# A change to a kernel

A Trainium2 kernel in raw Bass. Each change is traced through the code before it is run; then its result is given, and at the end why.

## The inputs

From the reference program:

~~~python
kernel_name = 'mk_seq_preln_d1_jaxref_r8_355e80'
_drawn_inputs = setup_inputs
def setup_inputs(seed: int=0):
    np.random.seed(seed)
    _w = jnp.asarray
    def _L0_attn_setup():
        import jax, jax.numpy as jnp
        import numpy as np
        D_MODEL = 128
        N_HEADS = 16
        D_K = D_MODEL // N_HEADS
        IDX_HEADS = 4
        IDX_DIM = 64
        TOP_K = 64
        ROPE_BASE = 1250
        NEG_INF = -1e+30
        def _rope(x):
            b, s, h, d = x.shape
            inv_freq = 1.0 / ROPE_BASE ** (jnp.arange(0, d, 2, dtype=jnp.float32) / d)
            t = jnp.arange(s, dtype=jnp.float32)
            freqs = jnp.outer(t, inv_freq)
            cos = jnp.cos(freqs)[None, :, None, :]
            sin = jnp.sin(freqs)[None, :, None, :]
            x1, x2 = (x[..., ::2], x[..., 1::2])
            o1 = x1 * cos - x2 * sin
            o2 = x2 * cos + x1 * sin
            return jnp.stack([o1, o2], axis=-1).reshape(b, s, h, d).astype(x.dtype)
        key = jax.random.key(seed)
        ks = jax.random.split(key, 6)
        B, S, D = (2, 256, D_MODEL)
        sd = 1.0 / np.sqrt(D)
        return {'x': jax.random.normal(ks[0], (B, S, D), jnp.float32), 'qkv_w': jax.random.uniform(ks[1], (3 * D, D), jnp.float32, -sd, sd), 'wo_w': jax.random.uniform(ks[2], (D, D), jnp.float32, -sd, sd), 'iq_w': jax.random.uniform(ks[3], (IDX_HEADS * IDX_DIM, D), jnp.float32, -sd, sd), 'ik_w': jax.random.uniform(ks[4], (IDX_DIM, D), jnp.float32, -sd, sd), 'iw_w': jax.random.uniform(ks[5], (IDX_HEADS, D), jnp.float32, -sd, sd)}
    _L0_attn_in = _L0_attn_setup()
    def _L0_ffn_setup():
        import jax, jax.numpy as jnp
        import numpy as np
        N_EMBD = 128
        N_STATE = 512
        key = jax.random.key(seed)
        k_x, k_w1, k_b1, k_w2, k_b2 = jax.random.split(key, 5)
        x = jax.random.normal(k_x, (4, 256, N_EMBD), dtype=jnp.float32)
        w1 = jax.random.normal(k_w1, (N_EMBD, N_STATE), dtype=jnp.float32) * (1.0 / np.sqrt(N_EMBD))
        b1 = jax.random.normal(k_b1, (N_STATE,), dtype=jnp.float32) * 0.02
        w2 = jax.random.normal(k_w2, (N_STATE, N_EMBD), dtype=jnp.float32) * (1.0 / np.sqrt(N_STATE))
        b2 = jax.random.normal(k_b2, (N_EMBD,), dtype=jnp.float32) * 0.02
        return {'x': x, 'w1': w1, 'b1': b1, 'w2': w2, 'b2': b2}
    _L0_ffn_in = _L0_ffn_setup()
    _d = {'L0_attn_x': _L0_attn_in['x'], 'L0_attn_qkv_w': _L0_attn_in['qkv_w'], 'L0_attn_wo_w': _L0_attn_in['wo_w'], 'L0_attn_iq_w': _L0_attn_in['iq_w'], 'L0_attn_ik_w': _L0_attn_in['ik_w'], 'L0_attn_iw_w': _L0_attn_in['iw_w'], 'L0_ffn_w1': _L0_ffn_in['w1'], 'L0_ffn_b1': _L0_ffn_in['b1'], 'L0_ffn_w2': _L0_ffn_in['w2'], 'L0_ffn_b2': _L0_ffn_in['b2']}
    _x0 = _d['L0_attn_x']
    _d['L0_attn_x'] = jax.random.normal(jax.random.fold_in(jax.random.key(seed), 1), (4, 1024, 128), dtype=_x0.dtype)
    del _x0
    return _d
def setup_inputs(seed=0):
    import zlib
    import numpy as np
    out = dict(_drawn_inputs(seed))
    spreads = {}
    factors = {'L0_ffn_b1': 5.116, 'L0_ffn_b2': 3.331}
    for name, (base, spread) in spreads.items():
        noise = np.random.default_rng([zlib.crc32(name.encode()), seed]).standard_normal(out[name].shape)
        drawn = base * np.exp(spread * noise) if base else spread * noise
        out[name] = jnp.asarray(drawn.astype(out[name].dtype))
    for name, factor in factors.items():
        out[name] = (out[name] * factor).astype(out[name].dtype)
    return out
~~~

## The kernel

This version passes the check below. Parts that the changes do not touch are left out, as marked.

~~~python
from contextlib import ExitStack
import concourse.bass as bass
from concourse import mybir
F32 = mybir.dt.float32
BF16 = mybir.dt.bfloat16
ALU = mybir.AluOpType
ACT = mybir.ActivationFunctionType
AX = mybir.AxisListType
P = 128
BANK = 512
B, S, D = 4, 1024, 128
HEADS, DK = 16, 8
IH, ID = 4, 64
TOPK = 64
STATE = 512
HG, HL = 4, 4
TILES = S // P
GROUPS = S // BANK
PARTS = 3
KROWS = PARTS * PARTS * DK
KC = KROWS + PARTS
# ... lines 22 to 28 left out
STEPS = [(hg, g, j) for hg in range(HG) for g in range(GROUPS) for j in range(4 * g + 4)]
CHUNKS = [(i, c, min(BANK, P * (i + 1) - c), h)
          for i in range(TILES) for c in range(0, P * (i + 1), BANK) for h in range(IH)]
NSTEP, NCHUNK, NPAIR = len(STEPS), len(CHUNKS), 2 * len(STEPS)
assert NSTEP == NCHUNK == 48
NGRP = HG * GROUPS
HALF_CHUNKS = 16
GROUP_END = [k for k in range(NSTEP) if k + 1 == NSTEP or STEPS[k + 1][:2] != STEPS[k][:2]]
def span(k):
    _, g, j = STEPS[k]
    t0 = max(P * j, BANK * g)
    return t0, BANK * (g + 1) - t0
# ... lines 41 to 47 stand in the diff
COST_SUM = sum(PAIR_COST)
def windows(first, last):
    return [first + (last - first) * sum(PAIR_COST[:p]) / COST_SUM for p in range(PAIRS + 1)]
def chunk_times(start, lead):
    times = []
    for c, (i, _, _, _) in enumerate(CHUNKS):
        p = i // 2
        mine = [x for x, ch in enumerate(CHUNKS) if ch[0] // 2 == p]
# ... lines 56 to 61 stand in the diff
    start = windows(0.0, 0.93)
    chunks_at = [[] for _ in range(NSTEP)]
    for c, aim in enumerate(chunk_times(start, 0.02)):
        if aim >= 0.0:
# ... lines 66 to 72 stand in the diff
        events.setdefault((p, min(ROUNDS, r)), []).append((what, n))
    return chunks_at, events
SLOTS = 4
FIRST = 2
def plan_first():
    slots = SLOTS * (GROUPS * B - FIRST)
    start = windows(0.10, 0.85)
    chunks_at = [[] for _ in range(slots)]
    for c, aim in enumerate(chunk_times(start, 0.0)):
# ... lines 82 to 88 left out
CHUNKS_AT, EVENTS = plan_batch()
FIRST_CHUNKS, FIRST_ROUNDS = plan_first()
QK_DMAS = 3 + 5
INDEX_DMAS = 6 + 4
class Chain:
    def __init__(self, eng, sem):
        self.eng, self.sem, self.count = eng, sem, 0
# ... lines 96 to 98 left out
    def wait(self, behind=0):
        if self.count > behind:
            self.eng.wait_ge(self.sem, self.count - behind)
# ... lines 102 to 104 left out
    def step(self):
        self.count += 1
        self.eng.sem_inc(self.sem, 1)
        self.wait()
    def restart(self):
        self.count = 0
        self.eng.sem_clear(self.sem)
class Selection:
    def __init__(self, nc, ctx, iw_all):
        def sb(name, shape, dt):
            return ctx.enter_context(nc.sbuf_tensor(name, shape, dt))
        def sem(name):
            return ctx.enter_context(nc.semaphore(name))
# ... lines 118 to 125 left out
        self.hidden = sb("hidden", [P, TILES, S], BF16)
        self.dots_ps = ctx.enter_context(nc.psum_tensor("dots_ps", [P, 2, BANK], F32))
        self.s_iqk = [sem(f"index_operands_loaded{r}") for r in range(2)]
        self.s_dots = sem("dots_ready")
        self.s_relu = sem("relu_ready")
        self.s_relu_used = sem("relu_used")
        self.s_index = sem("index_ready")
        self.s_sel = sem("selected")
    def load(self, sp, t, b):
        for half in range(2):
            n = BANK * (half + 1)
            for combo, pair in enumerate(((0, 0), (1, 1), (0, 2))):
                for lo, part in enumerate(pair):
                    src = t["iq_parts"][b, part, :, :, BANK * half:BANK * (half + 1)]
                    sp.dma_start(self.iq_op[ID * lo:ID * lo + ID, half, combo],
                                 src.rearrange("h d t -> d h t")).then_inc(self.s_iqk[half], 16)
# ... lines 142 to 145 left out
    def dots(self, pe, n, c):
        i, c0, wd, h = CHUNKS[c]
        half = i // 4
        if c == 0:
            pe.wait_ge(self.s_iqk[0], 16 * INDEX_DMAS * n + 16 * INDEX_DMAS)
        if c == HALF_CHUNKS:
            pe.wait_ge(self.s_iqk[1], 16 * INDEX_DMAS * n + 16 * INDEX_DMAS)
        if c >= 2 or not isinstance(n, int):
            pe.wait_ge(self.s_relu, NCHUNK * n + c - 1)
        qc = slice(P * (i % 4), P * (i % 4) + P)
        for m, kc in enumerate((0, 0, 1)):
            last = self.nc.tensor.matmul(self.dots_ps[:, c % 2, 0:wd], self.iq_op[:, half, m, h, qc],
                                         self.ik_op[:, half, kc, c0:c0 + wd], start=(m == 0), stop=(m == 2))
        last.then_inc(self.s_dots, 1)
    def keep_positive(self, act, n, c):
        i, c0, wd, h = CHUNKS[c]
        act.wait_ge(self.s_dots, NCHUNK * n + c + 1)
        if c >= 4 or not isinstance(n, int):
            act.wait_ge(self.s_relu_used, NCHUNK * n + c - 3)
        self.nc.scalar.activation(self.relu[:, c % 4, 0:wd], self.dots_ps[:, c % 2, 0:wd],
                                  ACT.Relu).then_inc(self.s_relu, 1)
# ... lines 167 to 169 left out
    def combine(self, pool, chain, n, c):
        nc = self.nc
        i, c0, wd, h = CHUNKS[c]
        dst = self.index[:, i % RING, c0:c0 + wd]
        weight = self.iw_cur[:, i, h:h + 1]
        if h == 0 and c0 == 0 and (i >= RING or not isinstance(n, int)):
            pool.wait_ge(self.s_sel, TILES * n + i - RING + 1)
        pool.wait_ge(self.s_relu, NCHUNK * n + c + 1)
# ... lines 178 to 181 left out
        else:
            chain.link(nc.gpsimd.tensor_scalar(r, r, weight, 0.0, ALU.mult, ALU.add))
            pool.wait_ge(self.s_relu_used, NCHUNK * n + c)
# ... lines 185 to 222 left out
def project_and_select_first(nc, t, ident, identb, sel, v_all, iw_all, q_op, k_op, bound, s_init, s_qk):
    with ExitStack() as ctx:
        def sb(name, shape, dt):
            return ctx.enter_context(nc.sbuf_tensor(name, shape, dt))
# ... lines 227 to 422 left out
            def turned(n):
                if n >= 2:
                    act.wait_ge(s_mm, NPROD * (n - 1))
                act.wait_ge(s_t, n + 1)
                nc.scalar.copy(xT[:, n % 2], ps[:, 0]).then_inc(s_xT, 1)
# ... lines 428 to 475 left out
        def _(pool):
# ... lines 477 to 499 left out
            nc.gpsimd.memset(q_op[64:KC, 1], 0.0).then_inc(s_init, 1)
# ... lines 501 to 524 left out
        def _(pe):
# ... lines 526 to 529 left out
            def turn(n):
# ... lines 531 to 533 left out
                for j in range(NT):
                    last = nc.tensor.transpose(ps[:, 0, P * j:P * (j + 1)], xn[:, j], ident[:])
                last.then_inc(s_t, 1)
# ... lines 537 to 542 left out
            for n in range(NA):
# ... lines 544 to 559 left out
                for e in range(2):
                    for j in range(2):
                        tile = 2 * e + j
                        last = nc.tensor.matmul(ps[:, 1 + e, (P + IH) * j:(P + IH) * (j + 1)],
                                                xT[:, n % 2, P * tile:P * (tile + 1)],
                                                w[:, COL["v"]:COL["v"] + P + IH], start=True, stop=True)
                    last.then_inc(s_mm, 1)
                pe.wait_ge(s_rc, 2 * n + 2)
                pe.wait_ge(s_sq, 2 * n + 2)
                for m in range(2 * NT):
                    last = nc.tensor.matmul(ps[:, 3, HEADS * m:HEADS * (m + 1)],
                                            squares[:, m // NT, P * (m % NT):P * (m % NT + 1)], head_of[:],
                                            start=True, stop=True)
                last.then_inc(s_nm, 1)
# ... lines 574 to 581 left out
            for a in range(2):
                last = nc.tensor.transpose(ps[0:HEADS, 1, P * a:P * (a + 1)], peak2[:, a], ident[:])
            last.then_inc(s_pt, 1)
            pe.wait_ge(s_pk, 2)
            nc.tensor.matmul(ps[0:1, 2, 0:HEADS], peak_product[:], ident[0:HEADS, 0:HEADS], start=True,
                             stop=True).then_inc(s_hb, 1)
def attend_all(nc, t, ident, identb, sel, v_all, q_op, k_op, bound, s_qk, ffn):
    with ExitStack() as ctx:
        def sb(name, shape, dt):
# ... lines 591 to 596 stand in the diff
        probs = sb("probs", [P, PB, HL, BANK], F32)
# ... lines 598 to 613 stand in the diff
        s_hid = [sem("hidden_t_even_ready"), sem("hidden_t_odd_ready")]
        s_v = sem("values_placed")
        s_sc = sem("logits_ready")
        s_p = sem("probs_ready")
        s_pv = sem("pv_done")
        s_mask = sem("weights_masked")
        s_oc = sem("out_copied")
        s_ot = sem("out_turned")
        s_norm = sem("normalised")
        s_ms = sem("max_logits_ready")
        s_mt = sem("max_taken")
        s_mtop = sem("maxima_ready")
        s_mturn = sem("maxima_turned")
        s_neg = sem("neg_parts_ready")
        s_cl = sem("max_rows_loaded")
        s_st = sem("rows_stored")
        s_chv = sem("vector_chain")
        s_chp = sem("pool_chain")
# ... lines 632 to 658 stand in the diff
                    if hg == 2 and index:
                        next_index(b + 2)
            with sp.Fori(0, B - 2) as b:
                batch(b, True, True)
            batch(B - 2, True, False)
            ffn.load_weights(sp, t)
            sp.wait_ge(s_st, 16)
            for half in range(2):
                ffn.load_rows(sp, t, 0, half)
            batch(B - 1, False, False)
# ... lines 669 to 693 stand in the diff
                        nc.tensor.matmul(bank, q_op[0:KROWS, r, hl, P * i:P * (i + 1)],
                                         k_op[0:KROWS, r, hl, c0:c0 + wd], start=True, stop=False,
                                         skip_group_check=True)
                        for j in range(c0 // P, (c0 + wd) // P):
                            last = nc.tensor.matmul(bank[:, P * j - c0:P * j - c0 + P],
                                                    hidden_t[:, j, P * i:P * (i + 1)], identb[:],
# ... lines 700 to 712 stand in the diff
                    for e in range(2):
                        if 2 * p + e < hidden_heads:
                            nc.tensor.matmul(pair[:, e, 0:wd], identb[:], hidden_t[:, j, t0:t0 + wd],
                                             start=True, stop=False)
                    for e in range(2):
                        last = nc.tensor.matmul(pair[:, e, 0:wd], k_op[:, r, 2 * p + e, P * j:P * (j + 1)],
                                                q_op[:, r, 2 * p + e, t0:t0 + wd],
                                                start=(2 * p + e >= hidden_heads), stop=True)
                    last.then_inc(s_sc, 1)
            def weigh(b, k, masked=False):
                hg, g, j = STEPS[k]
                t0, wd = span(k)
                n = GROUPS * hg + g
                if k == 0:
                    pe.wait_ge(s_v, b + 1)
                if j == 0 and not (isinstance(b, int) and b == 0 and n == 0):
# ... lines 729 to 797 stand in the diff
                last_batch(B - 1, False)
        @block.scalar
        def _(act):
            def exponents(b, k, banks=2):
                t0, wd = span(k)
                act.wait_ge(s_pv, NSTEP * b + max(k - PB + 1, 0))
                for p in range(2):
                    act.wait_ge(s_sc, NPAIR * b + 2 * k + p + 1)
                    nc.scalar.activation(probs[:, k % PB, 2 * p:2 * p + 2, 0:wd],
                                         pair_banks[(2 * k + p) % banks][:, :, 0:wd],
                                         ACT.Exp, scale=LOGIT_SCALE).then_inc(s_p, 1)
            def copy_out(b, n):
# ... lines 810 to 842 stand in the diff
        def _(pool):
            chain = Chain(pool, s_chp)
            chain.link(nc.gpsimd.memset(v_op[:, :, :, DK:VW], 0.0))
            nc.gpsimd.memset(v_op[:, :, :, DK:DK + 1], 1.0).then_inc(s_fill, 1)
            pool.wait_ge(s_fill, 1)
            def place_values(b):
                pool.wait_ge(s_pv, NSTEP * b)
                nc.gpsimd.tensor_copy(v_op[:, :, :, 0:DK],
                                      v_all[:, bass.ds(TILES * b, TILES), :].rearrange("p j (h d) -> p j h d", h=HEADS)
                                      ).then_inc(s_v, 1)
            def store(b):
                pool.wait_ge(s_norm, NGRP * b + NGRP)
                pool.dma_start(t["rows"][b], rows_out[:]).then_inc(s_st, 16)
            with pool.Fori(0, B - 1) as b:
                place_values(b)
                sel.begin_combine(chain, b + 1)
                for c in range(NCHUNK):
                    sel.combine(pool, chain, b + 1, c)
                store(b)
            place_values(B - 1)
            store(B - 1)
        @block.vector
        def _(dve):
# ... lines 866 to 894 stand in the diff
                exact_chain.link(nc.vector.tensor_copy(neg_parts[:, 1], neg[:, 1]))
                nc.vector.tensor_tensor(neg_parts[:, 2], neg[:, 1], neg_parts[:, 1],
                                        ALU.subtract).then_inc(s_neg, 1)
            def normalise(b, n):
                hg, g = n // GROUPS, n % GROUPS
                dve.wait_ge(s_ot, NGRP * b + n + 1)
                if n == 0 and not (isinstance(b, int) and b == 0):
                    dve.wait_ge(s_st, 16 * b)
                src = ps_t[:].rearrange("p (c h v) -> p c h v", c=4, h=HL)
                chain.link(nc.vector.reciprocal(recip[:], src[:, :, :, DK]))
# ... lines 905 to 943 stand in the diff
FFN_DMAS = 5
class FinishInputs:
    def __init__(self, nc, ctx):
        def sb(name, shape):
            return ctx.enter_context(nc.sbuf_tensor(name, shape, F32))
# ... lines 949 to 958 left out
    def load_rows(self, sp, t, b, half):
        rows = t["rows"][b, :, self.NT * half:self.NT * (half + 1)]
        sp.dma_start(self.orow[:, half], rows).then_inc(self.s_x[half], 16)
        sp.dma_start(self.xs[:, half], t["x"][b, half]).then_inc(self.s_x[half], 16)
    def load_weights(self, sp, t):
        for dst, name in ((self.wo, "wo"), (self.w1, "w1"), (self.b1, "b1"), (self.w2, "w2"), (self.b2, "b2")):
            sp.dma_start(dst[:], t[name]).then_inc(self.s_w, 16)
def finish_all(nc, t, ident, ffn):
    with ExitStack() as ctx:
        def sb(name, shape, dt):
            return ctx.enter_context(nc.sbuf_tensor(name, shape, dt))
        def sem(name):
            return ctx.enter_context(nc.semaphore(name))
# ... lines 972 to 985 left out
        ps = ctx.enter_context(nc.psum_tensor("psf", [P, 8, BANK], F32))
# ... lines 987 to 989 left out
        s_x2 = sem("x2_ready")
# ... lines 991 to 998 left out
        s_y = sem("ffn_products")
        s_res = sem("result_ready")
        s_st = sem("result_stored")
        s_ch = sem("vector_chain_f")
# ... lines 1003 to 1019 stand in the diff
            def turn_attn(b, half):
                n = 2 * b + half
                pe.wait_ge(s_x[half], 32 * b + 32)
                pe.wait_ge(s_oT, n)
                for j in range(NT):
                    last = nc.tensor.transpose(ps[:, 0, P * j:P * (j + 1)], orow[:, half, j], ident[:])
                last.then_inc(s_ot, 1)
            def project(n):
                pe.wait_ge(s_x2, n)
                pe.wait_ge(s_oT, n + 1)
                for j in range(NT):
                    last = nc.tensor.matmul(ps[:, 1, P * j:P * (j + 1)], oT[:, P * j:P * (j + 1)], wo[:],
                                            start=True, stop=True)
                last.then_inc(s_pr, 1)
            def turn_xn(n):
                pe.wait_ge(s_xT, n)
                pe.wait_ge(s_xn, n + 1)
                for j in range(NT):
                    last = nc.tensor.transpose(ps[:, 2, P * j:P * (j + 1)], xn[:, j], ident[:])
                last.then_inc(s_t, 1)
            def batch(b, more):
                for half in range(2):
                    n = 2 * b + half
                    pe.wait_ge(s_g, NH * n)
                    pe.wait_ge(s_xT, n + 1)
# ... lines 1045 to 1056 stand in the diff
                        for m in range(NH):
# ... lines 1058 to 1063 stand in the diff
                project(half)
            turn_xn(0)
            with pe.Fori(0, B - 1) as b:
                batch(b, True)
            batch(B - 1, False)
        @block.scalar
        def _(act):
            def copy_attn(n):
                act.wait_ge(s_pr, n)
                act.wait_ge(s_ot, n + 1)
                nc.scalar.copy(oT[:], ps[:, 0]).then_inc(s_oT, 1)
            def copy_xn(n):
                act.wait_ge(s_h, NH * n)
                act.wait_ge(s_t, n + 1)
                nc.scalar.copy(xT[:], ps[:, 2]).then_inc(s_xT, 1)
            def batch(b, more):
                for half in range(2):
                    n = 2 * b + half
                    act.wait_ge(s_y, n)
# ... lines 1083 to 1090 stand in the diff
            copy_attn(0)
            copy_attn(1)
            copy_xn(0)
            with act.Fori(0, B - 1) as b:
                batch(b, True)
            batch(B - 1, False)
# ... lines 1097 to 1105 left out
        def _(dve):
            chain = Chain(dve, s_ch)
            def residual_and_norm(b, half):
# ... lines 1109 to 1113 left out
                nc.vector.tensor_tensor(x2[:, half].rearrange("p j d -> p (j d)"), ps[:, 1],
                                        xs[:, half].rearrange("p j d -> p (j d)"), ALU.add).then_inc(s_x2, 1)
                dve.wait_ge(s_x2, n + 1)
# ... lines 1117 to 1125 left out
                for j in range(NT):
                    last = nc.vector.tensor_scalar(xn[:, j], x2[:, half, j], mv[:, j, 0:1], rstd[:, j:j + 1],
                                                   ALU.subtract, ALU.mult)
                last.then_inc(s_xn, 1)
# ... lines 1130 to 1132 left out
            def batch(b, more):
                chain.restart()
                for half in range(2):
                    n = 2 * b + half
                    dve.wait_ge(s_y, n + 1)
                    dve.wait_ge(s_st, 32 * b)
                    nc.vector.tensor_tensor(res[:, half].rearrange("p j d -> p (j d)"), ps[:, 7],
                                            x2[:, half].rearrange("p j d -> p (j d)"), ALU.add).then_inc(s_res, 1)
                    if more:
                        residual_and_norm(b + 1, half)
# ... lines 1143 to 1148 left out
def build(nc, t):
    with ExitStack() as ctx:
        ident = ctx.enter_context(nc.sbuf_tensor("ident", [P, P], F32))
        ffn = FinishInputs(nc, ctx)
        with ExitStack() as inner:
            def sb(name, shape, dt):
                return inner.enter_context(nc.sbuf_tensor(name, shape, dt))
            identb = sb("identb", [P, P], BF16)
            v_all = sb("v_all", [P, B * TILES, P], F32)
            iw_all = sb("iw_all", [P, B * TILES, IH], F32)
            q_op = sb("q_op", [KC, 2, HL, S], BF16)
# ... lines 1160 to 1163 left out
            s_qk = [inner.enter_context(nc.semaphore(f"qk_loaded{r}")) for r in range(2)]
            sel = Selection(nc, inner, iw_all)
# ... lines 1166 to 1168 left out
def kernel(**inputs):
# ... lines 1170 to 1208 left out
    t["iq_parts"] = nc.dram_tensor("iq_parts", (B, PARTS, IH, ID, S), BF16, kind="Internal").ap()
    for name in ("q", "k", "ik"):
        rows = ID if name == "ik" else P
        t[name + "_parts"] = nc.dram_tensor(name + "_parts", (B, PARTS, rows, S), BF16, kind="Internal").ap()
# ... lines 1213 to 1218 left out
~~~

## The check

Each version is built for the chip and then run in the instruction-level simulator with its race detector on. The run must end, and the outputs must be finite and agree with the reference within bounds. A version can fail by a data race, a semaphore race, a deadlock, NaN or inf, wrong values, a read of memory that it has not written, or a refusal by the build. The simulator fills memory that was never written with NaN and refuses most reads of bytes that still belong to an earlier tile. The race detector takes semaphore waits and drains, with what follows from them, as order. Queue order serves between TensorE's matmuls and transposes, except in the row-tile case below; on another engine it does not order a compute instruction's write after an earlier compute instruction's read, whatever the distance. It also counts as data races, when nothing orders them, two engines on one PSUM bank and 32-partition quadrant, reads included; two matmuls from different row tiles of one tiling mode into one bank and quadrant; and two Pool instructions in which different Q7 cores both read or both write the same 16 partitions, the cores being counted from each operand's start partition. A wait on an engine's compute instruction covers its earlier compute instructions. Most reads of SBUF or PSUM bytes last written under another tensor's name are refused, padding included.

## Change 1, to the kernel above

~~~diff
--- before.py
+++ after.py
@@ -41,7 +41,7 @@
 ROUNDS = TOPK // 8
 PAIRS = TILES // 2
 PB = 3
-MASKED = slice(1, HL)
+UNMASKED = 1
 RING = 4
 EARLY = 2 * IH
 PAIR_COST = [2 * (2 * p + 1) + 3.0 for p in range(PAIRS)]
@@ -56,6 +56,13 @@
         share = (c - mine[0]) / len(mine)
         times.append(max(0.0, start[p - 1] - lead + (start[p] - start[p - 1]) * 0.85 * share) if p else -1.0)
     return times
+NTURN = 6
+NEXT_TURNS = {41: 0, 43: 1}
+TURNS = {0: (2, 3), 1: (4, 5)}
+EARLY_AT = {0: range(0, 3), 1: range(3, 6), 2: range(6, EARLY)}
+def turned_blocks(v):
+    g = int(v >= 2)
+    return [(j, max(4 * g, j), 4 * g + 4) for j in (2 * v - 4 * g, 2 * v - 4 * g + 1)]
 def plan_batch():
     wide = [span(k)[1] for k in range(NSTEP)]
     done = [sum(wide[:k + 1]) / sum(wide) for k in range(NSTEP)]
@@ -66,7 +73,8 @@
             chunks_at[next(k for k in range(NSTEP) if done[k] >= aim)].append(c)
     events = {}
     todo = [(done[k + 1] if k + 1 < NSTEP else 2.0, "norm", n) for n, k in enumerate(GROUP_END)]
-    todo += [(done[(NSTEP // HG) * hg - 2] if hg else -1.0, "max", hg) for hg in range(HG)]
+    todo += [(done[GROUP_END[n - 1] - 1] if n else -1.0, "max", n) for n in range(NGRP)]
+    todo += [(done[k], "turn", v) for k, v in NEXT_TURNS.items()]
     for when, what, n in sorted(todo):
         p = max([x for x in range(PAIRS) if start[x] <= when], default=0)
         r = int(ROUNDS * max(when - start[p], 0) / (start[p + 1] - start[p]))
@@ -591,6 +599,8 @@
             return ctx.enter_context(nc.sbuf_tensor(name, shape, dt))
         def sem(name):
             return ctx.enter_context(nc.semaphore(name))
+        NMAX = (TILES // GROUPS) * HL
+        NCL = 16 * PARTS * HL
         v_op = sb("v_op", [P, TILES, HEADS, VW], F32)
         hidden = sel.hidden
         hidden_t = sb("hidden_t", [P, TILES, S], BF16)
@@ -598,16 +608,20 @@
         out_t = sb("out_t", [P, 2, BANK], F32)
         recip = sb("recip", [P, 4, HL], F32)
         rows_out = sb("rows_out", [P, TILES, D], F32)
-        top = sb("top", [P, TILES * HL], F32)
-        neg = sb("neg", [TILES * HL, 3, P], F32)
-        neg_parts = sb("neg_parts", [TILES * HL, PARTS, P], BF16)
+        top = sb("top", [P, NMAX], F32)
+        neg = sb("neg", [NMAX, 3, P], F32)
+        neg_parts = sb("neg_parts", [NMAX, PARTS, P], BF16)
         ps_s = ctx.enter_context(nc.psum_tensor("ps_s", [P, 4, BANK], F32))
         ps_o = ctx.enter_context(nc.psum_tensor("ps_o", [P, BANK], F32))
         ps_d = sel.dots_ps
         ps_t = ctx.enter_context(nc.psum_tensor("ps_t", [P, BANK], F32))
         pair_banks = [ps_s[:, 0:2], ps_s[:, 2:4], ps_d[:, 0:2]]
-        turn_banks = [ps_t[:].bitcast(BF16), ps_d[:, 0].bitcast(BF16),
-                      ps_s[:, 2].bitcast(BF16), ps_s[:, 3].bitcast(BF16)]
+        turn_bank = ps_t[:].bitcast(BF16)
+        def turned(v, e):
+            blocks = turned_blocks(v)
+            j, lo, hi = blocks[e]
+            at = P * (blocks[0][2] - blocks[0][1]) if e else 0
+            return hidden_t[:, j, P * lo:P * hi], turn_bank[:, at:at + P * (hi - lo)]
         s_relu, s_sel = sel.s_relu, sel.s_sel
         s_fill = sem("value_operand_filled")
         s_turned = sem("selection_turned")
@@ -632,27 +646,29 @@
         s_cht = sem("selection_chain")
         s_chm = sem("maxima_chain")
         block = ctx.enter_context(nc.Block())
-        NMAX = TILES * HL
         @block.sync
         def _(sp):
-            def load_maxima(b, hg):
-                sp.wait_ge(s_neg, HG * b + hg + 1)
-                sp.wait_ge(s_cl, 32)
+            def load_maxima(b, hg, g):
+                sp.wait_ge(s_neg, NGRP * b + GROUPS * hg + g + 1)
                 for p in range(PARTS):
-                    dst = q_op[KROWS + p:KROWS + p + 1, hg % 2].rearrange("o h (i t) -> o (h i) t", i=TILES)
-                    sp.dma_start(dst, neg_parts[:, p, :]).then_inc(s_cl, 16)
+                    for hl in range(HL):
+                        dst = q_op[KROWS + p:KROWS + p + 1, hg % 2, hl, BANK * g:BANK * (g + 1)]
+                        sp.dma_start(dst.rearrange("o (i t) -> o i t", i=TILES // GROUPS),
+                                     neg_parts[4 * hl:4 * hl + 4, p, :]).then_inc(s_cl, 16)
             src = bound["row"][:].rearrange("o (n t) -> o n t", n=1).broadcast_to([1, HL * S // BANK, BANK])
             for r in range(2):
                 sp.dma_start(q_op[KROWS:KROWS + 1, r].rearrange("o h (n t) -> o (h n) t", t=BANK), src)\
                   .then_inc(s_cl, 16)
             exact = sp.value_load(bound["exact"][0:1, 0:1], min_val=0, max_val=1)
+            sp.wait_ge(s_cl, 32)
             def next_index(b):
                 sp.wait_ge(sel.s_dots, NCHUNK * b)
                 sel.load(sp, t, b)
             def batch(b, more, index):
                 for hg in range(HG):
                     with sp.If(exact > 0):
-                        load_maxima(b, hg)
+                        for g in range(GROUPS):
+                            load_maxima(b, hg, g)
                     if hg + 2 < HG or more:
                         sp.wait_ge(s_sc, NPAIR * b + (NPAIR // HG) * (hg + 1))
                         load_head_group(sp, t, q_op, k_op, s_qk, b + (hg + 2) // HG, (hg + 2) % HG)
@@ -669,25 +685,28 @@
             sp.wait_ge(s_st, 16 * B)
         @block.tensor
         def _(pe):
-            def turn_selection(b, more):
-                pe.wait_ge(s_relu, NCHUNK * b + NCHUNK + (EARLY if more else 0))
-                pe.wait_ge(s_p, NPAIR * b)
-                pe.wait_ge(s_norm, NGRP * b)
-                pe.wait_ge(s_sel, TILES * b + TILES)
-                for j in range(TILES):
-                    if j >= 4:
-                        pe.wait_ge(s_hid[j % 2], TILES // 2 * b + (j - 4) // 2 + 1)
-                    for i in range(j, TILES):
-                        last = nc.tensor.transpose(turn_banks[j % 4][:, P * (i - j):P * (i - j + 1)],
-                                                   hidden[:, i, P * j:P * (j + 1)], identb[:])
-                    last.then_inc(s_turned, 1)
-            def row_maxima(b, hg):
+            def turn_selection(b, v, normalised):
+                pe.wait_ge(s_sel, TILES * b + (TILES // 2 if v < 2 else TILES))
+                pe.wait_ge(s_norm, normalised)
+                for e in range(2):
+                    pe.wait_ge(s_hid[e], NTURN * b + v)
+                at = 0
+                for j, lo, hi in turned_blocks(v):
+                    for i in range(lo, hi):
+                        last = nc.tensor.transpose(turn_bank[:, at:at + P], hidden[:, i, P * j:P * (j + 1)], identb[:])
+                        at += P
+                last.then_inc(s_turned, 1)
+            def row_maxima(b, hg, g):
                 r = hg % 2
-                pe.wait_ge(s_p, NPAIR * b + (NPAIR // HG) * hg)
+                n = GROUPS * hg + g
+                first = NMAX * (NGRP * b + n)
+                pe.wait_ge(s_p, NPAIR * b + 2 * (GROUP_END[n - 1] + 1 if n else 0))
+                for e in range(2):
+                    pe.wait_ge(s_hid[e], NTURN * b + (NTURN if g else 2))
                 for m in range(NMAX):
-                    i, hl = m // HL, m % HL
+                    i, hl = 4 * g + m // HL, m % HL
                     if m >= 2:
-                        pe.wait_ge(s_mt, NMAX * (HG * b + hg) + m - 1)
+                        pe.wait_ge(s_mt, first + m - 1)
                     for c0 in range(0, P * (i + 1), BANK):
                         wd = min(BANK, P * (i + 1) - c0)
                         bank = ps_s[:, 2 * (m % 2) + c0 // BANK, 0:wd]
@@ -700,13 +719,15 @@
                                                     start=False, stop=(P * (j + 1) == c0 + wd),
                                                     skip_group_check=True)
                     last.then_inc(s_ms, 1)
-                pe.wait_ge(s_mtop, HG * b + hg + 1)
+                pe.wait_ge(s_mtop, NGRP * b + n + 1)
                 nc.tensor.transpose(ps_s[0:NMAX, 0, 0:P], top[:], ident[:]).then_inc(s_mturn, 1)
-                pe.wait_ge(s_cl, 32 + 16 * PARTS * (HG * b + hg + 1))
+                pe.wait_ge(s_cl, 32 + NCL * (NGRP * b + n + 1))
             def logits(b, k, hidden_heads=HL, banks=2):
                 hg, g, j = STEPS[k]
                 r = hg % 2
                 t0, wd = span(k)
+                if hg == 0:
+                    pe.wait_ge(s_hid[j % 2], NTURN * b + 2 * g + j // 2 + 1)
                 for p in range(2):
                     pair = pair_banks[(2 * k + p) % banks]
                     pe.wait_ge(s_p, NPAIR * b + max(2 * k + p + 1 - banks, 0))
@@ -729,69 +750,80 @@
                     pe.wait_ge(s_oc, NGRP * b + n)
                 pe.wait_ge(s_p, NPAIR * b + 2 * k + 2)
                 if masked:
-                    pe.wait_ge(s_mask, k + 1)
+                    pe.wait_ge(s_mask, 2 * k + 2)
                 for hl in range(HL):
                     last = nc.tensor.matmul(ps_o[VW * hl:VW * (hl + 1), t0 - BANK * g:BANK],
                                             v_op[:, j, HL * hg + hl, :], probs[:, k % PB, hl, 0:wd],
                                             start=(j == 0), stop=(k in GROUP_END))
                 last.then_inc(s_pv, 1)
-            def turn_out(b, n):
+            def turn_out(b, n, more=False):
                 pe.wait_ge(s_oc, NGRP * b + n + 1)
                 if n:
                     pe.wait_ge(s_norm, NGRP * b + n)
+                for e in range(2):
+                    if n == 0:
+                        pe.wait_ge(s_hid[e], NTURN * b + NTURN)
+                    if n == NGRP - 1 and more:
+                        pe.wait_ge(s_hid[e], NTURN * b + NTURN + 2)
                 for c in range(4):
                     last = nc.tensor.transpose(ps_t[:, P * c:P * (c + 1)], out_t[:, n % 2, P * c:P * (c + 1)],
                                                ident[:])
                 last.then_inc(s_ot, 1)
+            def load_done(b, hg):
+                pe.wait_ge(s_qk[hg % 2], 16 * QK_DMAS * (2 * b + hg // 2 + 1))
             def begin(b, k):
                 hg, g, j = STEPS[k]
-                if g == 0 and j == 0:
-                    pe.wait_ge(s_qk[hg % 2], 16 * QK_DMAS * (2 * b + hg // 2 + 1))
+                if j == 0:
+                    load_done(b, hg)
                     with pe.If(exact > 0):
-                        row_maxima(b, hg)
+                        row_maxima(b, hg, g)
                 logits(b, k)
-            def batch(b, more):
-                if more:
-                    for c in range(EARLY):
-                        sel.dots(pe, b + 1, c)
-                turn_selection(b, more)
-                for half in range(2):
-                    pe.wait_ge(s_hid[half], TILES // 2 * b + TILES // 2)
+            def batch(b):
                 begin(b, 0)
                 for k in range(NSTEP):
                     if k + 1 < NSTEP:
                         begin(b, k + 1)
+                    if k in TURNS:
+                        turn_selection(b, TURNS[k][0], NGRP * b)
                     weigh(b, k)
+                    if k in TURNS:
+                        turn_selection(b, TURNS[k][1], NGRP * b)
                     if k - 1 in GROUP_END:
                         turn_out(b, GROUP_END.index(k - 1))
-                    if more:
-                        for c in CHUNKS_AT[k]:
-                            sel.dots(pe, b + 1, c)
-                turn_out(b, NGRP - 1)
+                    for c in EARLY_AT.get(k, []):
+                        sel.dots(pe, b + 1, c)
+                    for c in CHUNKS_AT[k]:
+                        sel.dots(pe, b + 1, c)
+                    if k in NEXT_TURNS:
+                        turn_selection(b + 1, NEXT_TURNS[k], NGRP * b + NGRP - 1)
+                turn_out(b, NGRP - 1, True)
             def last_batch(b, exact_maxima):
                 def begin_last(k):
                     hg, g, j = STEPS[k]
-                    if g == 0 and j == 0:
-                        pe.wait_ge(s_qk[hg % 2], 16 * QK_DMAS * (2 * b + hg // 2 + 1))
+                    if j == 0:
+                        load_done(b, hg)
                         if exact_maxima:
-                            row_maxima(b, hg)
-                    logits(b, k, HL if exact_maxima else MASKED.start, banks=3)
+                            row_maxima(b, hg, g)
+                    logits(b, k, HL if exact_maxima else UNMASKED, banks=3)
                 begin_last(0)
                 begin_last(1)
                 for k in range(NSTEP):
                     if k + 2 < NSTEP:
                         begin_last(k + 2)
+                    if k in TURNS:
+                        turn_selection(b, TURNS[k][0], NGRP * b)
                     weigh(b, k, masked=True)
+                    if k in TURNS:
+                        turn_selection(b, TURNS[k][1], NGRP * b)
                     if k - 1 in GROUP_END:
                         turn_out(b, GROUP_END.index(k - 1))
                 turn_out(b, NGRP - 1)
             pe.wait_ge(s_cl, 32)
             exact = pe.value_load(bound["exact"][0:1, 0:1], min_val=0, max_val=1)
+            for v in range(2):
+                turn_selection(0, v, 0)
             with pe.Fori(0, B - 1) as b:
-                batch(b, True)
-            turn_selection(B - 1, False)
-            for half in range(2):
-                pe.wait_ge(s_hid[half], TILES // 2 * B)
+                batch(b)
             with pe.If(exact > 0):
                 last_batch(B - 1, True)
             with pe.If(exact < 1):
@@ -810,33 +842,36 @@
                 act.wait_ge(s_pv, NSTEP * b + GROUP_END[n] + 1)
                 act.wait_ge(s_ot, NGRP * b + max(n - 1, 0))
                 nc.scalar.copy(out_t[:, n % 2], ps_o[:]).then_inc(s_oc, 1)
-            def take_turned(b):
-                for j in range(1, TILES, 2):
-                    act.wait_ge(s_turned, TILES * b + j + 1)
-                    act.wait_ge(s_sc, NPAIR * b)
-                    nc.scalar.copy(hidden_t[:, j, P * j:S], turn_banks[j % 4][:, 0:S - P * j]).then_inc(s_hid[1], 1)
-            def batch(b, more):
-                if more:
-                    for c in range(EARLY):
-                        sel.keep_positive(act, b + 1, c)
-                take_turned(b)
+            def take_turned(b, v):
+                act.wait_ge(s_turned, NTURN * b + v + 1)
+                dst, src = turned(v, 1)
+                nc.scalar.copy(dst, src).then_inc(s_hid[1], 1)
+            def batch(b):
                 exponents(b, 0)
                 for k in range(NSTEP):
                     if k + 1 < NSTEP:
                         exponents(b, k + 1)
+                    for v in TURNS.get(k, []):
+                        take_turned(b, v)
                     if k in GROUP_END:
                         copy_out(b, GROUP_END.index(k))
-                    if more:
-                        for c in CHUNKS_AT[k]:
-                            sel.keep_positive(act, b + 1, c)
+                    for c in EARLY_AT.get(k, []):
+                        sel.keep_positive(act, b + 1, c)
+                    for c in CHUNKS_AT[k]:
+                        sel.keep_positive(act, b + 1, c)
+                    if k in NEXT_TURNS:
+                        take_turned(b + 1, NEXT_TURNS[k])
+            for v in range(2):
+                take_turned(0, v)
             with act.Fori(0, B - 1) as b:
-                batch(b, True)
-            take_turned(B - 1)
+                batch(b)
             exponents(B - 1, 0, 3)
             exponents(B - 1, 1, 3)
             for k in range(NSTEP):
                 if k + 2 < NSTEP:
                     exponents(B - 1, k + 2, 3)
+                for v in TURNS.get(k, []):
+                    take_turned(B - 1, v)
                 if k in GROUP_END:
                     copy_out(B - 1, GROUP_END.index(k))
         @block.gpsimd
@@ -866,29 +901,23 @@
             chain = Chain(dve, s_chv)
             picks = Chain(dve, s_cht)
             exact_chain = Chain(dve, s_chm)
-            def take_turned(b):
-                for j in range(0, TILES, 2):
-                    dve.wait_ge(s_turned, TILES * b + j + 1)
-                    dve.wait_ge(s_sc, NPAIR * b)
-                    nc.vector.tensor_copy(hidden_t[:, j, P * j:S],
-                                          turn_banks[j % 4][:, 0:S - P * j]).then_inc(s_hid[0], 1)
-            def maxima(b, hg):
+            def take_turned(b, v):
+                dve.wait_ge(s_turned, NTURN * b + v + 1)
+                dst, src = turned(v, 0)
+                nc.vector.tensor_copy(dst, src).then_inc(s_hid[0], 1)
+            def maxima(b, n):
                 exact_chain.restart()
                 for m in range(NMAX):
-                    i = m // HL
-                    dve.wait_ge(s_ms, NMAX * (HG * b + hg) + m + 1)
-                    if P * (i + 1) <= BANK:
-                        src, axis = ps_s[:, 2 * (m % 2), 0:P * (i + 1)], AX.X
-                    else:
-                        src = ps_s[:].rearrange("p c t -> p (c t)")[:, 2 * BANK * (m % 2):2 * BANK * (m % 2) + P * (i + 1)]
-                        axis = AX.X
-                    last = nc.vector.tensor_reduce(top[:, TILES * (m % HL) + i:TILES * (m % HL) + i + 1], src, axis, ALU.max)
-                    last.then_inc(s_mt, 1)
-                dve.wait_ge(s_mt, NMAX * (HG * b + hg + 1))
+                    i, hl = 4 * (n % GROUPS) + m // HL, m % HL
+                    dve.wait_ge(s_ms, NMAX * (NGRP * b + n) + m + 1)
+                    src = ps_s[:, 2 * (m % 2):2 * (m % 2) + 2].rearrange("p c t -> p (c t)")[:, 0:P * (i + 1)]
+                    nc.vector.tensor_reduce(top[:, 4 * hl + i % 4:4 * hl + i % 4 + 1], src, AX.X,
+                                            ALU.max).then_inc(s_mt, 1)
+                dve.wait_ge(s_mt, NMAX * (NGRP * b + n + 1))
                 dve.sem_inc(s_mtop, 1)
-                dve.wait_ge(s_mturn, HG * b + hg + 1)
-                if not (isinstance(b, int) and b == 0 and hg == 0):
-                    dve.wait_ge(s_cl, 32 + 16 * PARTS * (HG * b + hg))
+                dve.wait_ge(s_mturn, NGRP * b + n + 1)
+                if n or not isinstance(b, int):
+                    dve.wait_ge(s_cl, 32 + NCL * (NGRP * b + n))
                 exact_chain.link(nc.vector.tensor_scalar(neg[:, 0], ps_s[0:NMAX, 0, 0:P], -1.0, None, ALU.mult))
                 exact_chain.link(nc.vector.tensor_copy(neg_parts[:, 0], neg[:, 0]))
                 exact_chain.link(nc.vector.tensor_tensor(neg[:, 1], neg[:, 0], neg_parts[:, 0], ALU.subtract))
@@ -905,39 +934,47 @@
                 dst = rows_out[:, 4 * g:4 * g + 4, 32 * hg:32 * hg + 32].rearrange("p c (h d) -> p c h d", h=HL)
                 rb = recip[:].rearrange("p c (h o) -> p c h o", o=1).broadcast_to([P, 4, HL, DK])
                 nc.vector.tensor_tensor(dst, src[:, :, :, 0:DK], rb, ALU.mult).then_inc(s_norm, 1)
-            def batch(b, more):
+            def batch(b):
                 chain.restart()
                 picks.restart()
-                take_turned(b)
                 for p in range(PAIRS):
                     for r in range(ROUNDS + 1):
                         for what, n in EVENTS.get((p, r), []):
                             if what == "norm":
                                 normalise(b, n)
+                            elif what == "turn":
+                                take_turned(b + 1, n)
                             else:
                                 with dve.If(exact > 0):
                                     maxima(b, n)
-                        if more and r < ROUNDS:
+                                if n == 0:
+                                    for v in range(2, NTURN):
+                                        take_turned(b, v)
+                        if r < ROUNDS:
                             sel.select(dve, picks, b + 1, p, r)
             def mask(b, k):
                 hg, g, j = STEPS[k]
                 t0, wd = span(k)
-                heads = HL - MASKED.start
-                dve.wait_ge(s_p, NPAIR * b + 2 * k + 2)
-                w = probs[:, k % PB, MASKED, 0:wd]
-                bias = hidden_t[:, j, t0:t0 + wd].rearrange("p (o t) -> p o t", o=1).broadcast_to([P, heads, wd])
-                nc.vector.scalar_tensor_tensor(w, bias, -1.0, w, ALU.is_ge, ALU.mult).then_inc(s_mask, 1)
+                for p, heads in ((1, slice(UNMASKED, 2)), (2, slice(2, HL))):
+                    dve.wait_ge(s_p, NPAIR * b + 2 * k + p)
+                    w = probs[:, k % PB, heads, 0:wd]
+                    bias = hidden_t[:, j, t0:t0 + wd].rearrange("p (o t) -> p o t", o=1)
+                    nc.vector.scalar_tensor_tensor(w, bias.broadcast_to([P, heads.stop - heads.start, wd]), -1.0, w,
+                                                   ALU.is_ge, ALU.mult).then_inc(s_mask, 1)
             exact = dve.value_load(bound["exact"][0:1, 0:1], min_val=0, max_val=1)
+            for v in range(2):
+                take_turned(0, v)
             with dve.Fori(0, B - 1) as b:
-                batch(b, True)
+                batch(b)
             chain.restart()
-            take_turned(B - 1)
-            dve.wait_ge(s_hid[1], TILES // 2 * B)
             for k in range(NSTEP):
-                if k % (NSTEP // HG) == 0:
+                hg, g, j = STEPS[k]
+                if j == 0:
                     with dve.If(exact > 0):
-                        maxima(B - 1, k // (NSTEP // HG))
+                        maxima(B - 1, GROUPS * hg + g)
                 mask(B - 1, k)
+                for v in TURNS.get(k, []):
+                    take_turned(B - 1, v)
                 if k - 2 in GROUP_END:
                     normalise(B - 1, GROUP_END.index(k - 2))
             normalise(B - 1, NGRP - 1)
@@ -1003,17 +1040,20 @@
         block = ctx.enter_context(nc.Block())
         @block.sync
         def _(sp):
-            def batch(b, more):
+            def batch(b, loads):
                 for half in range(2):
                     n = 2 * b + half
-                    if more:
-                        sp.wait_ge(s_x2, n + 1)
-                        ffn.load_rows(sp, t, b + 1, half)
+                    if half < loads:
+                        sp.wait_ge(s_x2, n + 2)
+                        ffn.load_rows(sp, t, b + 1 + half, 1 - half)
                     sp.wait_ge(s_res, n + 1)
                     sp.dma_start(t["out"][b, half], res[:, half]).then_inc(s_st, 16)
-            with sp.Fori(0, B - 1) as b:
-                batch(b, True)
-            batch(B - 1, False)
+            sp.wait_ge(s_x2, 1)
+            ffn.load_rows(sp, t, 1, 0)
+            with sp.Fori(0, B - 2) as b:
+                batch(b, 2)
+            batch(B - 2, 1)
+            batch(B - 1, 0)
             sp.wait_ge(s_st, 16 * 2 * B)
         @block.tensor
         def _(pe):
@@ -1045,12 +1085,8 @@
                     for m in range(NH):
                         nc.tensor.matmul(ps[:, 3 + m], w1[:, P * m:P * (m + 1)], xT[:], start=True,
                                          stop=True).then_inc(s_h, 1)
-                        if m == 1 and more:
-                            turn_attn(b + 1, half)
-                    if half == 0 or more:
-                        turn_xn(n + 1)
                     if more:
-                        project(n + 2)
+                        turn_attn(b + 1, half)
                     pe.wait_ge(s_res, n)
                     pe.wait_ge(s_g, NH * n + NH)
                     for j in range(NT):
@@ -1058,6 +1094,10 @@
                             last = nc.tensor.matmul(ps[:, 7, P * j:P * (j + 1)], h[:, m, P * j:P * (j + 1)],
                                                     w2[:, m], start=(m == 0), stop=(m == NH - 1))
                     last.then_inc(s_y, 1)
+                    if half == 0 or more:
+                        turn_xn(n + 1)
+                    if more:
+                        project(n + 2)
             pe.wait_ge(s_w, 16 * FFN_DMAS)
             for half in range(2):
                 turn_attn(0, half)
@@ -1083,8 +1123,8 @@
                     for m in range(NH):
                         act.wait_ge(s_h, NH * n + m + 1)
                         nc.scalar.activation(h[:, m], ps[:, 3 + m], ACT.Gelu, bias=b1[:, m:m + 1]).then_inc(s_g, 1)
-                        if m == 1 and more:
-                            copy_attn(n + 2)
+                    if more:
+                        copy_attn(n + 2)
                     if half == 0 or more:
                         copy_xn(n + 1)
             act.wait_ge(s_w, 16 * FFN_DMAS)
~~~

### Trace

1. Diff, hunk by hunk.
- `MASKED` becomes `UNMASKED = 1`.
- New plan tables `NTURN`, `NEXT_TURNS`, `TURNS`, `EARLY_AT` and `turned_blocks`.
- `plan_batch` now has a "max" event per group (8) and two "turn" events.
- `top`, `neg`, `neg_parts` shrink to `NMAX = 16`, and all turning of the selection goes through one PSUM bank, `ps_t`.
- SP: `load_maxima` works per group, with 12 DMAs on `s_cl`.
- PE: `turn_selection` has 6 turns per batch. `row_maxima`, `logits`, `weigh` and `turn_out` change their waits. `batch` drops the leading early dots loop and issues those chunks at steps 0 to 2.
- ACT: `take_turned` takes one turn, and the early `keep_positive` calls move to steps 0 to 2.
- DVE: `take_turned`, `maxima` and `mask` (two increments per step) change, and turns 2 to 5 follow the first "max" event.
- FFN: row loads start one half earlier; attention turns, `turn_xn` and `project` are reordered against the products.

2. Turn geometry. v=0 gives (0,0,4),(1,1,4), 7 blocks. v=1 gives j=2,3, 3 blocks. v=2 gives (0,4,8),(1,4,8), 8 blocks, or 1024 bf16 columns = 2048 bytes, exactly one bank. v=3 is the same for j=2,3. v=4 has 4+3 blocks and v=5 has 2+1. Every lower-triangle block is covered, and `at` in `turned` matches the PE's running `at`.

3. Is `hidden_t` ready for the logits? `logits` at hg 0 waits for `s_hid[j % 2] >= 6b + 2g + j//2 + 1`. For k=0 that is 6b+1 (turn 0); for k=4 (g=1, j=0) it is 6b+3 (turn 2); for j=7 it is 6b+6 (turn 5). Each count names the turn that writes the block, even j from DVE and odd j from ACT. Turns 2 and 3 are issued at step 0, 4 and 5 at step 1, and `logits(b, 4)` at step 3, so the order holds.

4. Is the single `ps_t` bank safe between engines? Turn v waits for both `s_hid` at 6b+v, so both copies of turn v-1 are complete. `turn_out(b, 0)` waits for both at 6b+6. Turn 0 of b+1 is issued at k=41 after `s_norm >= 8b+7`. GROUP_END is 3,11,15,23,27,35,39,47, so seven turn_outs have been issued by then and the seventh is normalised. `turn_out(b, 7)` waits for 6b+8. That bank closes.

5. Is `hidden` overwritten while turns still read it? DVE selects batch b+1 only after `take_turned(b, 2..5)`, whose last wait is `s_turned >= 6b+6`, after every transpose of batch b. Closed.

6. Chunk order, using the printed planner. `PAIR_COST` is 5, 9, 13, 17, sum 44. `windows(0.0, 0.93)` gives start[0]=0, start[1]=0.1057. Chunks 0 to 7 are pair 0 (i=0 and 1, one column piece, 4 heads) and get aim -1.0, so `if aim >= 0.0` leaves them to `EARLY`. Pair 1 is chunks 8 to 15, with aim `max(0.0, 0 - 0.02 + 0.1057*0.85*share)`:
- c=8: 0.0
- c=9: 0.0
- c=10: 0.0025
- c=11: 0.0137
- c=12: 0.0249
- c=13: 0.0361
- c=14: 0.0474
- c=15: 0.0586

Widths per head group are 512+384+256+128, then 4*512, then 512+384+256+128 = 4608; times four = 18432. done[0] = 512/18432 = 0.0278, done[1] = 0.0486, done[2] = 0.0625. Thus `CHUNKS_AT[0]` = [8,9,10,11,12], `CHUNKS_AT[1]` = [13,14], and `CHUNKS_AT[2]` begins with 15.

7. How do those meet `EARLY_AT = {0: range(0, 3), 1: range(3, 6), 2: range(6, EARLY)}`? In the old code all 8 early chunks preceded step 0, so c=8 followed c=7. Now the issue order at step 0 is 0, 1, 2, 8, 9, 10, 11, 12, and 3 comes only at step 1. Does any wait count on chunk order?

8. PE trace at b=0, n=1. The first phase leaves `s_relu` at 48. `dots(1, 0)` waits for 47, `dots(1, 1)` for 48, `dots(1, 2)` for `48 + 2 - 1 = 49`, met once ACT has done chunk 0. The next call is `dots(1, 8)`: `pe.wait_ge(self.s_relu, NCHUNK * n + c - 1)` = 48+8-1 = 55.

9. Who can raise `s_relu` to 55? Only `keep_positive`, one per chunk. ACT at step 0 runs c=0, 1, 2, taking it to 51, then calls `keep_positive(1, 8)`, whose first wait is `s_dots >= 48+8+1 = 57`. Only the three early dots have been issued, so `s_dots` stands at 51. PE needs s_relu 55, held at 51; ACT needs s_dots 57, held at 51. Neither has other work ahead of that wait, and the waits sit in their own instruction streams. Pool combines c=0..2 in natural order and then needs `s_relu` at 52 for chunk 3. DVE's selection of pair 0 waits on it in turn. Nothing else increments either semaphore, so the cycle is closed whatever the timing.

10. Could this be skipped? The call stands in `batch(b)` inside `pe.Fori(0, B - 1)`, outside the `If` on `exact`, so the first trip reaches it on every input. The left-out lines 22 to 28 do not supply chunk data; `CHUNKS`, `chunk_times` and the fill of `chunks_at` are all printed.

11. Does anything fail earlier? Before the stall PE runs turns 0 and 1, logits 0 and 1, turn 2, `weigh(0)`, turn 3 and three dots. Turn 2 waits for both `s_hid` at 2, filled by the prologue copies. `weigh(0)` waits for `s_v` from Pool and `s_p` from ACT, both independent of the dots. Bank 0 of `dots_ps` is rewritten at c=0 after s_relu 47, so chunk 46's read is done, and bank 1 after 48. No race shows there.

12. Remaining places, briefly. `mask` increments twice per step, and `weigh` waits for 2k+2: consistent. `load_maxima` issues 3*4 DMAs of 16 = 192 = `NCL`: consistent. FFN row loads: at half 0 `s_x2 >= n+2` releases half 1, whose batch b rows were consumed by then. `turn_attn` still waits for `32 * b + 32` on its own half. `mask` and the FFN row loads come after the stall anyway.

13. Forecast: the early chunks were spread over steps 0 to 2, while chunks 8 to 12 stayed on step 0, and the semaphore counts assume chunk order. PE waits for s_relu 55 and ACT for s_dots 57 with both at 51, on the first loop trip and on every schedule. A hang ranks above any merely possible race.

Verdict before the run: it deadlocks (chance of passing: 3 in 100).

### Result

The version failed with a data race.

~~~text
PsumBankConflict: PSUM bank conflict (core 0): Activation READ(ps_t) and the earlier DVE READ(ps_t) both use PSUM bank 7, partitions 0-31, and nothing orders them: the earlier instruction is DVE instruction #332 and engine Activation is only synchronized with DVE instructions through #331.
Prior Instruction I-9941 : DVE TensorCopy wait:S[selection_turned]>=1 out=[dt.bfloat16@hidden_t_set:[[8192, 128], [1, 512]]] in=[dt.bfloat16@ps_t_set:[[1024, 128], [1, 512]]]  update:S[hidden_t_even_ready]++1
Current Instruction I-8285 : ACT TensorCopy wait:S[selection_turned]>=1 out=[dt.bfloat16@hidden_t_set+1152:[[8192, 128], [1, 384]]] in=[dt.bfloat16@ps_t_set+512:[[1024, 128], [1, 384]]]  update:S[hidden_t_odd_ready]++1
~~~

## Trying a fix

The message sets ACT's read of `ps_t` from column 512 (384 wide) against DVE's read of columns 0 to 511. Both are turn 0, both wait only for `selection_turned` >= 1, and both use bank 7. The change put both blocks of a turn into the single `turn_bank`; PE's `s_hid` waits separate one turn from the next, not the two copies within a turn. Disjoint columns do not help, as reads of one bank and quadrant must be ordered too. ACT's copy must therefore wait for DVE's increment of `s_hid[0]` for the same turn; one line covers all turns. The hang of step 9 also holds: chunks 8 to 12 precede chunk 3. Chunks from 8 on must start no earlier than the last `EARLY_AT` step, which keeps the spread.

~~~diff
--- before.py
+++ after.py
@@ -71,5 +71,5 @@
     for c, aim in enumerate(chunk_times(start, 0.02)):
         if aim >= 0.0:
-            chunks_at[next(k for k in range(NSTEP) if done[k] >= aim)].append(c)
+            chunks_at[next(k for k in range(max(EARLY_AT), NSTEP) if done[k] >= aim)].append(c)
     events = {}
     todo = [(done[k + 1] if k + 1 < NSTEP else 2.0, "norm", n) for n, k in enumerate(GROUP_END)]
@@ -845,4 +845,5 @@
             def take_turned(b, v):
                 act.wait_ge(s_turned, NTURN * b + v + 1)
+                act.wait_ge(s_hid[0], NTURN * b + v + 1)
                 dst, src = turned(v, 1)
                 nc.scalar.copy(dst, src).then_inc(s_hid[1], 1)
~~~

Each turn now runs PE, DVE, ACT, then the next turn, so the bank never has two readers. Chunks 8 to 15 follow 6 and 7 at step 2, and chunk order holds. The new risk is a cycle through ACT waiting for DVE: at steps 41 and 43 the index chunks are all issued, and turns 2 to 5 precede selection, so none appears. A fault hidden behind these two, in left-out lines or elsewhere, remains the main doubt. Chance of passing: 77 in 100.

The patched version passed the check.

The run confirms that the patched version passes; no chip run was made. The added wait on `s_hid[0]` is real order and cures the fault. It gives up the overlap of DVE's and ACT's copies of one turn, which one bank does not allow, and ACT now waits for DVE's copy of that turn. Neither hunk was run alone, so the hang itself was never seen.

## Why change 1 failed

The deciding rule is the check's: two engines on one PSUM bank and quadrant need an order between them, reads included. The Trainium skill's PSUM page agrees. Before the change, `turn_banks[j % 4]` gave the two engines different banks: even j on DVE used `ps_t` and `ps_s[:, 2]`, and odd j on ACT used `ps_d[:, 0]` and `ps_s[:, 3]`.

The second fault has its own rule: the `s_relu` and `s_dots` counts take chunks in index order, so every early chunk has to be issued before chunk 8.

A chip would be harmed by the race too: the PSUM page measures a ScalarE read overlapping a VectorE read of one bank and quadrant as raising `PSUM_COLLISION`, mostly with wrong data. Both copies were released together, so overlap is likely; not run.

The trace in hindsight. Step 4 went wrong. It checked turn v against turn v-1, "both copies of turn v-1 are complete", and closed the bank. It never compared the two copies of one turn with each other, although step 2 had already put both blocks in one bank.

Step 11's "No race shows there" is false, since the prologue copies it cites are the failing pair. Step 13 therefore ranked the faults wrongly: the race comes before the loop's first dots.

The deadlock of steps 6 to 9 recounts correctly, but no run reached it. The patched version does not have it: `range(max(EARLY_AT), NSTEP)` moves chunks 8 to 14 to step 2, where they and chunk 15 follow chunks 6 and 7.

To carry over. When a change packs data that two engines evacuate into one PSUM bank and 32-partition quadrant, compare the two readers of the same fill with each other as well as with the next writer; disjoint columns and a shared release wait give no order. Check prologue calls before ranking a fault inside the loop.
